# A change to a kernel

A Trainium2 kernel in raw Bass. Each change is traced through the code before it is run; then its result is given, and at the end why.

## The inputs

From the reference program:

~~~python
kernel_name = 'mk_macaron_d1_jaxref_r4_edfe48'
_drawn_inputs = setup_inputs
def setup_inputs(seed: int=0):
    np.random.seed(seed)
    _w = jnp.asarray
    def _L0_attn_setup():
        import jax, jax.numpy as jnp
        import numpy as np
        B, T, D = (2, 512, 256)
        H = 16
        HD = D // H
        WINDOW = 128
        N_GLOBAL = 1
        SCALE = 1.0 / np.sqrt(HD)
        def _attend_mask(T):
            idx = jnp.arange(T)
            dist = jnp.abs(idx[:, None] - idx[None, :])
            attend = dist <= WINDOW
            glb = idx < N_GLOBAL
            attend = attend | glb[:, None] | glb[None, :]
            return attend
        key = jax.random.key(seed)
        ks = jax.random.split(key, 5)
        scale_w = 1.0 / np.sqrt(D)
        return {'x': jax.random.normal(ks[0], (B, T, D), dtype=jnp.float32), 'Wq': jax.random.normal(ks[1], (D, D), dtype=jnp.float32) * scale_w, 'Wk': jax.random.normal(ks[2], (D, D), dtype=jnp.float32) * scale_w, 'Wv': jax.random.normal(ks[3], (D, D), dtype=jnp.float32) * scale_w, 'Wo': jax.random.normal(ks[4], (D, D), dtype=jnp.float32) * scale_w}
    _L0_attn_in = _L0_attn_setup()
    def _L0_ffn_setup():
        import jax, jax.numpy as jnp
        import numpy as np
        CAPACITY_FACTOR = 1.25
        key = jax.random.key(seed)
        ks = jax.random.split(key, 6)
        B, S, H, E = (4, 1024, 256, 8)
        scale = 1.0 / np.sqrt(H)
        return {'tokens': jax.random.normal(ks[0], (B, S, H), dtype=jnp.float32), 'gate_w': jax.random.normal(ks[1], (E, H), dtype=jnp.float32) * scale, 'w1': jax.random.normal(ks[2], (E, H, H), dtype=jnp.float32) * scale, 'b1': jax.random.normal(ks[3], (E, H), dtype=jnp.float32) * 0.01, 'w2': jax.random.normal(ks[4], (E, H, H), dtype=jnp.float32) * scale, 'b2': jax.random.normal(ks[5], (E, H), dtype=jnp.float32) * 0.01}
    _L0_ffn_in = _L0_ffn_setup()
    _d = {'L0_attn_x': _L0_attn_in['x'], 'L0_attn_Wq': _L0_attn_in['Wq'], 'L0_attn_Wk': _L0_attn_in['Wk'], 'L0_attn_Wv': _L0_attn_in['Wv'], 'L0_attn_Wo': _L0_attn_in['Wo'], 'L0_ffn_gate_w': _L0_ffn_in['gate_w'], 'L0_ffn_w1': _L0_ffn_in['w1'], 'L0_ffn_b1': _L0_ffn_in['b1'], 'L0_ffn_w2': _L0_ffn_in['w2'], 'L0_ffn_b2': _L0_ffn_in['b2']}
    _x0 = _d['L0_attn_x']
    _d['L0_attn_x'] = jax.random.normal(jax.random.fold_in(jax.random.key(seed), 1), (4, 2048, 256), dtype=_x0.dtype)
    del _x0
    return _d
def setup_inputs(seed=0):
    import zlib
    import numpy as np
    out = dict(_drawn_inputs(seed))
    spreads = {}
    factors = {}
    for name, (base, spread) in spreads.items():
        noise = np.random.default_rng([zlib.crc32(name.encode()), seed]).standard_normal(out[name].shape)
        drawn = base * np.exp(spread * noise) if base else spread * noise
        out[name] = jnp.asarray(drawn.astype(out[name].dtype))
    for name, factor in factors.items():
        out[name] = (out[name] * factor).astype(out[name].dtype)
    return out
~~~

## The kernel

This version passes the check below. Parts that the changes do not touch are left out, as marked.

~~~python
import concourse.bass as bass
from concourse import mybir
from contextlib import ExitStack
FP32 = mybir.dt.float32
BF16 = mybir.dt.bfloat16
I32 = mybir.dt.int32
ALU = mybir.AluOpType
ACT = mybir.ActivationFunctionType
AX = mybir.AxisListType
B, T, D = 4, 2048, 256
H, HD = 16, 16
E = 8
N = B * T
CAPACITY = int(1.25 * N / E)
EPS = 1e-5
LOGIT_SCALE = 0.25
WINDOW = 128
P = 128
NT = T // P
KC = D // P
HG = 4
NG = H // HG
SP = 32
VW = HD + 1
# ... lines 25 to 29 left out
C_IDENT = 0
# ... lines 31 to 36 left out
def build(nc, x, wqk, wback, wv, wo, gate, w1, b1, w2, b2, consts, x1, out):
    ctx = ExitStack()
    with ctx:
        def sb(name, shape, dt=FP32):
            return ctx.enter_context(nc.sbuf_tensor(name, shape, dt))
        q_stack = [sb(f"q_stack{i}", [P, HG, T], BF16) for i in range(2)]
        k_stack = [sb(f"k_stack{i}", [P, HG, T + 2 * WINDOW], BF16) for i in range(2)]
        xnT = sb("xnT", [P, KC, T])
        v_sb = sb("v_sb", [P, NT, H * VW + SP - VW])
        probs = sb("probs", [P, 4, HG, 3 * P])
# ... lines 47 to 53 stand in the diff
        wqk_sb = sb("wqk_sb", [P, NG, KC, P])
        wback_sb = sb("wback_sb", [P, NG, D])
        wv_sb = sb("wv_sb", [P, KC, D])
        wo_sb = sb("wo_sb", [P, KC, D])
        gate_sb = sb("gate_sb", [P, KC, E])
        con = sb("con", [P, C_END])
        ones = sb("ones", [P, P])
# ... lines 61 to 72 left out
        all_logits = sb("all_logits", [P, 2 * B * NT, E])
        logits = [all_logits[:, i * B * NT:(i + 1) * B * NT, :] for i in range(2)]
        stats = sb("stats", [P, 4, 6])
# ... lines 76 to 82 stand in the diff
        first_scaled = sb("first_scaled", [P, NG, SP])
        o0_norm = sb("o0_norm", [1, H, HD])
        flags_of = [sb(f"flags{i}", [1, E + 1], I32) for i in range(2)]
# ... lines 86 to 98 left out
        ident = con[:, C_IDENT:C_IDENT + P]
# ... lines 100 to 102 left out
        rank = con[:, C_RANK:C_RANK + E]
        v_heads = v_sb[:, :, 0:H * VW].rearrange("p t (h c) -> p t h c", c=VW)
        banks = [ctx.enter_context(nc.psum_tensor(f"bank{i}", [P, 512], FP32)) for i in range(8)]
        a_ring, b_ring, o_bank, misc = banks[0:3], banks[3:5], banks[5], banks[6:8]
# ... lines 107 to 112 stand in the diff
                 "piece1_ready", "piece2_ready", "piece3_ready", "stack0", "stack1", "stack2", "stack3",
                 "a_full", "a_free", "key0_ready", "max_piece", "max_rest", "max_stacked", "p0_diff",
# ... lines 115 to 121 left out
        S = sems
        def reset():
            nc.all_engine_barrier(sems_to_clear=range(min(nums), max(nums) + 1))
        def route(logits, flags):
# ... lines 126 to 133 left out
            with nc.Block() as block:
                @block.vector
                def _(dve):
                    done = [0]
                    def step(ins):
# ... lines 139 to 169 left out
                def _(act):
# ... lines 171 to 173 left out
                def _(pe):
# ... lines 175 to 178 left out
        def norm_tokens(load):
            with nc.Block() as block:
                @block.sync
                def _(sp):
                    load(sp)
                @block.vector
                def _(dve):
# ... lines 186 to 197 left out
                def _(pool):
# ... lines 199 to 205 left out
                def _(pe):
# ... lines 207 to 214 left out
                def _(act):
# ... lines 216 to 220 left out
        def experts(src, dst, flags):
# ... lines 222 to 231 left out
            with nc.Fori(0, N // 512) as c:
                norm_tokens(load=lambda sp: sp.dma_start(x_ring[0][:, :, :], chunk_of(src, c))
                            .then_inc(S["x_ring0"], 16))
                with nc.Fori(0, E) as e:
                    kept = nc.values_load(flags[0:1, bass.ds(e, 1)], min_val=0, max_val=1)
                    with nc.If(kept != 0):
                        with nc.Block() as block:
                            @block.sync
                            def _(sp):
# ... lines 241 to 246 left out
                            def _(pe):
# ... lines 248 to 262 left out
                            def _(act):
# ... lines 264 to 269 left out
                            def _(pool):
# ... lines 271 to 273 left out
                            def _(dve):
# ... lines 275 to 281 left out
                with nc.Block() as block:
                    @block.sync
                    def _(sp):
                        sp.dma_start(chunk_of(dst, c), x_ring[0][:, :, :]).then_inc(S["stored"], 16)
                        sp.wait_ge(S["stored"], 16)
                reset()
        LAG_B, LAG_PV = NT + 4, NT + 7
        LAG_TURN = LAG_PV + 4
# ... lines 290 to 301 left out
        def stages(nb, first):
            opens, begins, ends = {}, {}, {}
            def opening(step, quarter, *event):
                opens.setdefault(4 * step + quarter, []).append(event)
            def begin(step, quarter, *event):
# ... lines 307 to 323 stand in the diff
                    order.append((NT * NG * b - 20 + 4 * c if b else -16 + 2 * c, "EARLY", b, c))
                    late = NT * NG * (b + 1) + (24 if b < nb - 1 else LAG_TURN - 15) + 4 * c
                    order.append((late + 4, "LATE", b, c))
            order.sort(key=lambda item: item[0])
            for i, (step, phase, b, c) in enumerate(order):
                if phase == "EARLY":
                    end(step - 4 if b else -24, 0, "LOAD", i)
                else:
                    late = step - 4
                    end(late - 1, 0, "LOAD", i)
                    for p in range(2):
                        begin(late, 1, "TURN_ATTN", i, p)
                        opening(late, 2, "TURN_ATTN_IN", i, p)
# ... lines 337 to 344 stand in the diff
                    apart = 1 if t < 0 or 10 <= t % (NT * NG) < 44 else 2
                    for part in range(4):
                        begin(t, 1 + apart * part, "QK", n, c, part)
# ... lines 348 to 360 left out
            for b in range(nb):
# ... lines 362 to 373 left out
                for stage, t in enumerate((-5, -1, 3, 7, 11, 15, 23, 27, 31) if b else (1, 3, 5, 7, 9, 11, 23, 27, 31)):
                    for part in range(FIRST_PARTS[stage]):
                        begin(r + t, 3 + part // 2, "FIRST", b, stage, part)
                    late = (FIRST_PARTS[stage] + 1) // 2
                    opening(r + t, 3 + late, "FIRST_OUT" if stage == 2 else "FIRST_IN", b, stage)
                    if stage == 2:
                        end(r + t, 3 + late, "FIRST_IN", b, stage)
            if first:
# ... lines 382 to 388 stand in the diff
                end(last, ROUTE_OPS[1], "COUNT")
            return order, opens, begins, ends
# ... lines 391 to 400 stand in the diff
            steps = range(min(ends) // 4, max(max(opens), max(ends)) // 4 + 1)
            events = []
# ... lines 403 to 421 left out
            place, count, emptied, at = {}, [0, 0], [-1, -1], {}
            for now, event in enumerate(events):
# ... lines 424 to 433 left out
                elif kind in EMPTIED:
                    m, _ = place[(EMPTIED[kind],) + event[1:]]
                    assert emptied[m] is None, event
                    emptied[m] = now
            return order, events, place
# ... lines 439 to 445 stand in the diff
            for m in range(3):
                kept = [i for i in ring if i in late_index.values() and slot_of[i][0] == m]
                store_of.update({i: (S[f"stored{m}"], 16 * (n + 1)) for n, i in enumerate(kept)})
            def bank_of(*key):
                return misc[place[key][0]]
            def filled(*key):
                m, n = place[key]
                return S[f"misc_full{m}"], n + 1
            def emptied(*key):
                m, n = place[key]
                return S[f"misc_free{m}"], n + 1
            def claim(pe, *key):
                m, n = place[key]
                if n:
                    pe.wait_ge(S[f"misc_free{m}"], n)
            def full_sem(*key):
                return S[f"misc_full{place[key][0]}"]
            def free_sem(*key):
                return S[f"misc_free{place[key][0]}"]
# ... lines 465 to 468 left out
            def x_loaded(i):
# ... lines 470 to 472 left out
                return S[f"x_first{order[i][3]}"], 16
            def rows(array, i):
# ... lines 475 to 482 stand in the diff
                flat = xnT[:, :, :].rearrange("p k n -> p (k n)")
                wide = [flat[:, 112 * E * i:112 * E * i + tiles * E].rearrange("p (t e) -> p t e", e=E)
                        for i in range(4)]
                rows = [flat[:, 112 * (4 * E + i):112 * (4 * E + i) + tiles] for i in range(3)]
# ... lines 487 to 491 left out
            with nc.Block() as block:
                @block.sync
                def _(sp):
                    if first:
                        sp.dma_start(x_tiles(0), rows(dram, 0)).then_inc(S["x_first0"], 16)
                        for dst, src in (
# ... lines 498 to 500 left out
                            sp.dma_start(dst, src).then_inc(S["setup_in"], 16)
# ... lines 502 to 505 left out
                        for i in range(1, 4):
                            sp.dma_start(x_tiles(i), rows(dram, i)).then_inc(S[f"x_first{i}"], 16)
                        sp.dma_start(wo_sb[:, :, :], wo).then_inc(S["wo_in"], 16)
                    for kind, *n in events:
                        if kind == "LOAD":
                            i, = n
                            if i in slot_of:
# ... lines 513 to 521 stand in the diff
                        elif kind == "WBACK":
                            b, = n
                            if b:
                                sp.wait_ge(S["row_ready"], b)
# ... lines 526 to 529 left out
                        elif kind == "STACK":
                            g, c = n
                            i = 4 * g + c
                            if g >= 2:
                                sp.wait_ge(S["b_full"], HG * (NT * (g - 2) + min(4 * c + 5, NT)))
                            cols = slice(512 * c, 512 * (c + 1))
                            k_cols = slice(WINDOW + 512 * c, WINDOW + 512 * (c + 1))
                            for piece, ready in enumerate(("piece1_ready", "piece2_ready", "piece3_ready")):
                                sp.wait_ge(S[ready], i + 1)
                                for t in range(TERMS):
                                    at = slice(HD * t, HD * (t + 1))
# ... lines 541 to 546 left out
                        elif kind == "MAX":
                            g, = n
                            sp.wait_ge(S["max_piece"], 3 * g + 3)
# ... lines 550 to 552 left out
                        elif kind == "STORE":
                            i, = n
                            for p in range(2):
                                sp.wait_ge(*emptied("PROJECT", i, p))
                            sp.dma_start(rows(out, i), x_tiles(i)).then_inc(store_of[i][0], 16)
                    for m in range(3):
                        laps = [lap for s, lap in store_of.values() if s is S[f"stored{m}"]]
                        if laps:
                            sp.wait_ge(S[f"stored{m}"], max(laps))
                @block.tensor
                def _(pe):
                    if first:
                        pe.wait_ge(S["setup_in"], 16 * 7)
                        pe.wait_ge(S["pads_ready"], 1)
                        pe.wait_ge(S["k_ones"], 1)
# ... lines 568 to 574 stand in the diff
                                    last = pe.transpose(bank_of("XT", i, p)[:, (2 * k + t) * P:(2 * k + t + 1) * P],
                                                        xn[:, 2 * p + t, k * P:(k + 1) * P], ident)
# ... lines 577 to 592 stand in the diff
                            pe.wait_ge(S["attn_ready"], 4 * NG * b + 4 * (NG - 1) + c + 1)
                            if c == 0:
                                pe.wait_ge(S["first_row"], b + 1)
                            claim(pe, "TURN_ATTN", i, p)
# ... lines 597 to 601 left out
                            last.then_inc(full_sem("TURN_ATTN", i, p), 1)
                        elif kind == "PROJECT":
                            i, p, part = n
                            t, k = divmod(part, KC)
                            if part == 0:
                                pe.wait_ge(*emptied("TURN_ATTN", i, p))
                                if first and i == late_index[0, 0] and p == 0:
                                    pe.wait_ge(S["wo_in"], 16)
# ... lines 610 to 615 left out
                            if part == 3:
                                last.then_inc(full_sem("PROJECT", i, p), 1)
                        elif kind == "QK":
                            g, c, part = n
                            half, k = divmod(part, KC)
# ... lines 621 to 625 left out
                            for s in range(4):
                                at = 512 * c + 256 * half
# ... lines 628 to 632 left out
                                last.then_inc(full_sem("QK", g, c), 1)
                        elif kind == "VALUES":
# ... lines 635 to 639 left out
                            for s in range(4):
                                at = (2 * u + t) * P + SP * s
# ... lines 642 to 645 left out
                                last.then_inc(full_sem("VALUES", b, u), 1)
                        elif kind == "FIRST":
                            b, stage, part = n
                            m = bank_of("FIRST", b, stage)
                            if stage == 0:
                                pe.wait_ge(*emptied("XT", early_index[b, 0], 1))
                                claim(pe, "FIRST", b, stage)
                                for g in range(NG):
                                    for k in range(KC):
                                        for s in range(4):
                                            at = slice(SP * s, SP * (s + 1))
                                            last = pe.matmul(m[at, g:g + 1], wqk_sb[:, g, k, at], xnT[:, k, 0:1],
                                                             start=(k == 0), stop=(k == KC - 1))
                            elif stage == 1:
# ... lines 660 to 662 left out
                                for k in range(KC):
                                    for g in range(NG):
                                        for s in range(4):
                                            at = k * P + SP * s
# ... lines 667 to 669 left out
                            elif stage == 2:
                                half, k = divmod(part, KC)
# ... lines 672 to 675 left out
                                for g in range(4):
                                    at = 512 * g + 256 * half
# ... lines 678 to 717 left out
                                last.then_inc(full_sem("FIRST", b, stage), 1)
# ... lines 719 to 740 left out
                              .then_inc(full_sem("TURN_MAX", g), 1)
# ... lines 742 to 778 left out
                        elif kind == "COUNT":
                            pe.wait_ge(S["exp_ready"], HG * NT * NG * nb)
                            pe.wait_ge(S["route_step"], sum(ROUTE_OPS))
# ... lines 782 to 786 left out
                        elif kind == "TURN":
# ... lines 788 to 793 left out
                            last.then_inc(full_sem("TURN", n), 1)
                @block.scalar
                def _(act):
                    if first:
                        act.wait_ge(S["pads_ready"], 1)
                    for kind, *n in events:
                        if kind == "NORM":
# ... lines 801 to 811 stand in the diff
                            act.activation(turned(i)[:, :, 2 * P * p:2 * P * (p + 1)],
                                           bank_of("XT", i, p)[:, :].rearrange("p (k n) -> p k n", k=KC),
                                           ACT.Copy).then_inc(free_sem("XT", i, p), 1)
                        elif kind == "TURN_ATTN_IN":
                            i, p = n
                            _, _, b, c = order[i]
                            if c == 0 and p == 0:
                                act.wait_ge(S["peak_ready"], min(b + 2, nb))
                            act.wait_ge(*filled("TURN_ATTN", i, p))
                            act.activation(attnT[:, p, :, :],
                                           bank_of("TURN_ATTN", i, p)[:, :].rearrange("p (k n) -> p k n", k=KC),
                                           ACT.Copy).then_inc(free_sem("TURN_ATTN", i, p), 1)
                        elif kind == "PIECE1":
# ... lines 825 to 828 left out
                            act.wait_ge(*filled("QK", g, c))
                            act.activation(pieces[i % 2][:, 0, :], bank_of("QK", g, c)[:, :], ACT.Copy)\
                               .then_inc(S["piece1_ready"], 1)
                        elif kind == "PIECE2":
                            g, c = n
                            i = 4 * g + c
                            act.wait_ge(*emptied("QK", g, c))
# ... lines 836 to 842 left out
                                           ACT.Copy).then_inc(free_sem("VALUES", b, u), 1)
# ... lines 844 to 847 left out
                               .then_inc(free_sem("FIRST", b, 2), 1)
# ... lines 849 to 870 left out
                        elif kind == "K_ONES":
                            h, = n
                            act.activation(k_stack[1][KROWS:SROWS, h, :].rearrange("p (a b) -> p a b", b=P),
                                           ones[KROWS:SROWS, :].unsqueeze(1)
                                           .to_broadcast([SROWS - KROWS, (T + 2 * WINDOW) // P, P]),
                                           ACT.Copy).then_inc(S["k_ones1"], 1)
                        elif kind == "ROUTE" and n[1] == 1:
                            part, _ = n
                            _, wide, _ = route_view(part)
                            act.wait_ge(S["route_step"], ROUTE_OPS[0] * part + 2)
                            act.activation(wide[1], wide[0], ACT.Exp).then_inc(S["route_exp"], 1)
                        elif kind == "COPY_OUT":
                            n, = n
                            act.wait_ge(S["pv_done"], pv_count(4 * n + 3, 2))
                            if n:
                                act.wait_ge(*filled("TURN", n - 1))
                            act.activation(o_raw[:, :], o_bank[:, :], ACT.Copy).then_inc(S["o_copied"], 1)
                @block.gpsimd
                def _(pool):
# ... lines 890 to 892 left out
                    pool.memset(v_heads[:, :, :, HD], 1.0)
                    pool.memset(v_sb[:, :, H * VW:], 0.0).then_inc(S["v_pads"], 1)
# ... lines 895 to 914 stand in the diff
                            pool.wait_ge(S["piece2_ready"], i + 1)
                            pool.tensor_tensor(pieces[i % 2][:, 2, :], rest[:, :], pieces[i % 2][:, 1, :],
                                               ALU.subtract).then_inc(S["piece3_ready"], 1)
                        elif kind == "FIRST" and n[1] == 2 and n[2] == 0:
                            b, stage, part = n
                            pool.wait_ge(*filled("FIRST", b, 1))
# ... lines 921 to 935 left out
                        elif kind == "GLOB":
                            n, = n
                            g, quartet = divmod(n, 4)
                            pool.wait_ge(S["p0_ready"], g + 1)
                            if g % NG == 0 and quartet == 0:
                                pool.wait_ge(*emptied("FIRST", g // NG, 6))
                            if n:
                                pool.wait_ge(S["o_added"], n)
                            at = VW * HG * (g % NG)
                            pool.tensor_tensor(
# ... lines 946 to 949 left out
                                .to_broadcast([P, 4, HG, VW]), ALU.mult).then_inc(S["glob_ready"], 1)
                @block.vector
                def _(dve):
# ... lines 953 to 961 left out
                    for kind, *n in events:
                        if kind == "MOMENTS":
                            i, t = n
                            _, phase, b, c = order[i]
# ... lines 966 to 972 stand in the diff
                                dve.wait_ge(S["moments_ready"], 4 * i + t - 3)
                            dve.bn_stats(stats[:, t, :], x_tiles(i)[:, t, :]).then_inc(S["stats_ready"], 1)
                            dve.wait_ge(S["stats_ready"], 4 * i + t + 1)
                            dve.bn_aggr(mean_var[:, i % 2, t, :], stats[:, t, :]).then_inc(S["moments_ready"], 1)
                        elif kind == "ROUTE":
                            part, op = n
                            values, wide, rows = route_view(part)
                            tiles = ROUTE_TILES[part][1] - ROUTE_TILES[part][0]
                            spread = [r.unsqueeze(2).to_broadcast([P, tiles, E]) for r in rows]
                            ranks = rank.unsqueeze(1).to_broadcast([P, tiles, E])
# ... lines 983 to 990 stand in the diff
                            elif op == 2:
                                dve.wait_ge(S["route_exp"], part + 1)
                                last = dve.tensor_reduce(rows[1], wide[1], AX.X, ALU.add)
# ... lines 994 to 1012 left out
                            else:
                                at = slice(0, 64) if part == 0 and op == 17 else slice(64, 112) if part == 0 else slice(0, 16)
# ... lines 1015 to 1030 left out
                                wqk_sb[:, :, :, :].rearrange("p g k (x d h) -> p (g k x) d h", x=2, h=HG),
                                wqk_raw.rearrange("p (x h d) -> p x d h", h=HG, d=HD)).then_inc(S["wqk_ready"], 1)
                        elif kind == "GATE_IN":
# ... lines 1034 to 1042 stand in the diff
                            dve.wait_ge(*filled("PROJECT", i, p))
                            dve.tensor_tensor(x_tiles(i)[:, 2 * p:2 * p + 2, :],
                                              bank_of("PROJECT", i, p)[:, :].rearrange("p (t d) -> p t d", t=2),
                                              x_tiles(i)[:, 2 * p:2 * p + 2, :], ALU.add)\
                               .then_inc(free_sem("PROJECT", i, p), 1)
                        elif kind == "REST":
# ... lines 1049 to 1053 left out
                            dve.tensor_tensor(rest[:, :], bank_of("QK", g, c)[:, :], pieces[i % 2][:, 0, :],
                                              ALU.subtract).then_inc(free_sem("QK", g, c), 1)
                        elif kind == "FIRST_IN":
                            b, stage = n
                            m = bank_of("FIRST", b, stage)
                            done = free_sem("FIRST", b, stage)
                            if stage != 2:
                                dve.wait_ge(*filled("FIRST", b, stage))
# ... lines 1062 to 1120 left out
                        elif kind == "MAX":
# ... lines 1122 to 1126 left out
                            dve.wait_ge(*filled("TURN_MAX", g))
# ... lines 1128 to 1131 left out
                            dve.scalar_tensor_tensor(out=neg_rest[:, :], in0=top, scalar=-1.0,
                                                     in1=neg_max[0][:, :], op0=ALU.mult, op1=ALU.subtract)\
                               .then_inc(free_sem("TURN_MAX", g), 1)
                            dve.wait_ge(*emptied("TURN_MAX", g))
                            dve.tensor_copy(neg_max[1][:, :], neg_rest[:, :]).then_inc(S["max_piece"], 1)
                            dve.wait_ge(S["max_piece"], 3 * g + 2)
                            dve.tensor_tensor(neg_max[2][:, :], neg_rest[:, :], neg_max[1][:, :],
                                              ALU.subtract).then_inc(S["max_piece"], 1)
# ... lines 1140 to 1146 left out
                            dve.memset(p0_arg[0:1, 1, :], MASKED).then_inc(S["p0_arg_ready"], 1)
                        elif kind == "OUT":
# ... lines 1149 to 1155 stand in the diff
                            dve.wait_ge(S["glob_ready"], n + 1)
                            if n:
# ... lines 1158 to 1164 left out
                            dve.reciprocal(recip[:, :, :], o_add[:, :, :, HD]).then_inc(free_sem("TURN", n), 1)
                            dve.wait_ge(*emptied("TURN", n))
                            at = HG * HD * (g % NG)
# ... lines 1168 to 1197 left out
def constants():
# ... lines 1199 to 1211 left out
    for p in range(P):
        for g in range(NG):
            half, row = divmod(p, HG * HD)
# ... lines 1215 to 1255 left out
~~~

## The check

Each version is built for the chip and then run in the instruction-level simulator with its race detector on. The run must end, and the outputs must be finite and agree with the reference within bounds. A version can fail by a data race, a semaphore race, a deadlock, NaN or inf, wrong values, a read of memory that it has not written, or a refusal by the build. The simulator fills memory that was never written with NaN and refuses most reads of bytes that still belong to an earlier tile.

## Change 1, to the kernel above

~~~diff
--- before.py
+++ after.py
@@ -47,7 +47,15 @@
         attn = sb("attn", [P, NT, D])
         x_ring = [sb(f"x_ring{i}", [P, 4, D]) for i in range(3)]
         xn = sb("xn", [P, 4, D])
-        xn2T = sb("xn2T", [P, KC, 512])
+        wo_turned = sb("wo_turned", [P, KC, D])
+        gate_fold = sb("gate_fold", [P, KC, E])
+        gate_sum = sb("gate_sum", [P, E])
+        std_first = sb("std_first", [P, 2, NT])
+        neg_mean = sb("neg_mean", [P, 2, NT])
+        mean_move = sb("mean_move", [P, 4])
+        late_base = sb("late_base", [P, 2, 4, E])
+        late_raw = sb("late_raw", [P, 2, 4, E])
+        late_move = sb("late_move", [P, 4, E])
         attnT = sb("attnT", [P, 2, KC, 2 * P])
         pieces = [sb(f"pieces{i}", [P, 3, 512], BF16) for i in range(2)]
         rest = sb("rest", [P, 512])
@@ -76,7 +84,6 @@
         mean_var = sb("mean_var", [P, 2, 4, 2])
         var_eps = sb("var_eps", [P, 4])
         rstd = sb("rstd", [P, 2, 4])
-        neg_mean = sb("neg_mean", [P, 4])
         shift = sb("shift", [P, 2, 4])
         small = sb("small", [P, 64])
         uw = sb("uw", [P, KC, SP])
@@ -107,6 +114,7 @@
         names = ["setup_in", "wo_in", "x_first0", "x_first1", "x_first2", "x_first3", "x_ring0", "x_ring1", "x_ring2",
                  "wqk_ready", "pads_ready", "k_ones", "v_pads", "wback_in",
                  "stats_ready", "moments_ready", "eps_added", "rstd_ready", "shift_ready", "xn_ready",
+                 "base_ready", "move_ready", "moved", "fold_ready",
                  "misc_full0", "misc_full1", "misc_free0", "misc_free1",
                  "peak_ready", "peak0_ready", "sg_ready", "pg_ready", "pg_pads",
                  "row_copied", "row_recip", "row_ready", "first_row", "s0_ready",
@@ -307,17 +315,14 @@
                 begins.setdefault(4 * step + quarter, []).append(event)
             def end(step, quarter, *event):
                 ends.setdefault(4 * step + quarter, []).append(event)
-            def norm(i, step, gate, late):
+            def norm(i, step):
                 for t in range(4):
-                    end(step, 2 * t, "MOMENTS", i, t)
                     opening(step + 3, t, "NORM", i, t)
-                end(step + 1, 2, "RSTD", i)
                 for p in range(2):
                     begin(step + 4, 3, "XT", i, p)
                     opening(step + 5, 0, "XT_IN", i, p)
-                if gate:
-                    begin(step + 7, 2 + late, "GATE", i)
-                    opening(step + 7, 3 + late, "GATE_IN", i)
+                begin(step + 7, 2, "GATE", i)
+                opening(step + 7, 3, "GATE_IN", i)
             order = []
             for b in range(nb):
                 for c in range(4):
@@ -337,8 +342,15 @@
                         for part in range(4):
                             begin(late, 6 + 5 * p + part, "PROJECT", i, p, part)
                         opening(late, 10 + 5 * p, "PROJECT_IN", i, p)
+                    end(late, 1, "BASE", i)
+                    begin(late, 10, "GATE", i)
+                    opening(late, 11, "GATE_IN", i)
                     end(late + 4, 2, "STORE", i)
-                norm(i, step, first or phase == "LATE", int(phase == "LATE"))
+                for t in range(4):
+                    end(step, 2 * t, "MOMENTS", i, t)
+                end(step + 1, 2, "RSTD", i)
+                if phase == "EARLY":
+                    norm(i, step)
             for n in range(NG * nb):
                 for c in range(4):
                     t = NT * (n - 1) + 5 + 4 * c
@@ -382,7 +394,10 @@
                 end(-18, 1, "ORDER_HEADS")
                 for h in range(HG):
                     end(1 + 2 * h, 3, "K_ONES", h)
-                last = max(opens) // 4 + 1
+                for half in range(2):
+                    begin(2 + 4 * half, 3, "FOLD", half)
+                    opening(3 + 4 * half, 0, "FOLD_IN", half)
+                last = max(max(opens), max(ends)) // 4 + 1
                 for part, at in enumerate((NT * NG * nb + 1, last)):
                     for op in range(ROUTE_OPS[part]):
                         end(at, 4 * op + 3 if part == 0 else op, "ROUTE", part, op)
@@ -391,10 +406,10 @@
         ROUTE_OPS = (19, 18)
         ROUTE_TILES = ((0, 112), (112, 128))
         FIRST_PARTS = (1, 1, 4, 1, 1, 1, 1, 4, 1)
-        FILLS = ("XT", "TURN_ATTN", "PROJECT", "QK", "TURN_MAX", "TURN", "VALUES", "FIRST", "GATE")
+        FILLS = ("XT", "TURN_ATTN", "PROJECT", "QK", "TURN_MAX", "TURN", "VALUES", "FIRST", "GATE", "FOLD")
         PARTED = ("PROJECT", "QK", "VALUES", "FIRST")
         EMPTIED = {"XT_IN": "XT", "TURN_ATTN_IN": "TURN_ATTN", "PROJECT_IN": "PROJECT", "REST": "QK", "MAX": "TURN_MAX",
-                   "OUT": "TURN", "VALUES_IN": "VALUES", "FIRST_IN": "FIRST", "GATE_IN": "GATE"}
+                   "OUT": "TURN", "VALUES_IN": "VALUES", "FIRST_IN": "FIRST", "GATE_IN": "GATE", "FOLD_IN": "FOLD"}
         def schedule(nb, first):
             order, opens, begins, ends = stages(nb, first)
             items = NT * NG * nb
@@ -439,7 +454,9 @@
         def attend(nb, dram, batch_at, tiles_at, first):
             order, events, place = schedule(nb, first)
             late_index = {(b, c): i for i, (_, phase, b, c) in enumerate(order) if phase == "LATE"}
+            early = [i for i, (_, phase, b, c) in enumerate(order) if phase == "EARLY"]
             early_index = {(b, c): i for i, (_, phase, b, c) in enumerate(order) if phase == "EARLY"}
+            early_count = [sum(phase == "EARLY" for _, phase, _, _ in order[:i]) for i in range(len(order) + 1)]
             ring = [i for i, (_, phase, b, c) in enumerate(order) if phase == "LATE" or b > 0]
             slot_of = {i: (n % 3, n // 3) for n, i in enumerate(ring)}
             store_of = {}
@@ -475,8 +492,13 @@
                 _, _, b, c = order[i]
                 return array[batch_at(b), 512 * c:512 * (c + 1), :].rearrange("o (t p) d -> p (o t) d", p=P)
             def turned(i):
-                _, phase, b, c = order[i]
-                return xnT[:, :, 512 * c:512 * (c + 1)] if phase == "EARLY" else xn2T[:, :, :]
+                _, _, b, c = order[i]
+                return xnT[:, :, 512 * c:512 * (c + 1)]
+            def normed(i):
+                return S["xn_ready"], 4 * early_count[i + 1]
+            def late_at(i):
+                _, _, b, c = order[i]
+                return (4 * b + c) % 2
             def route_view(part):
                 first_tile, end_tile = ROUTE_TILES[part]
                 tiles = end_tile - first_tile
@@ -513,9 +535,11 @@
                                 m, lap = slot_of[i]
                                 if lap:
                                     before = ring[ring.index(i) - 3]
-                                    sp.wait_ge(S["xn_ready"], 4 * (before + 1))
                                     if before in store_of:
+                                        sp.wait_ge(S["moments_ready"], 4 * (before + 1))
                                         sp.wait_ge(*store_of[before])
+                                    else:
+                                        sp.wait_ge(*normed(before))
                                 sp.dma_start(x_tiles(i), rows(dram, i)).then_inc(S[f"x_ring{m}"], 16)
                             elif not first:
                                 sp.dma_start(x_tiles(i), rows(dram, i)).then_inc(S[f"x_first{i}"], 16)
@@ -568,7 +592,7 @@
                     for kind, *n in events:
                         if kind == "XT":
                             i, p = n
-                            pe.wait_ge(S["xn_ready"], 4 * i + 2 * p + 2)
+                            pe.wait_ge(S["xn_ready"], 4 * early_count[i] + 2 * p + 2)
                             claim(pe, "XT", i, p)
                             for k in range(KC):
                                 for t in range(2):
@@ -577,16 +601,46 @@
                             last.then_inc(full_sem("XT", i, p), 1)
                         elif kind == "GATE":
                             i, = n
-                            pe.wait_ge(*emptied("XT", i, 1))
+                            fresh = order[i][1] == "EARLY"
+                            if fresh:
+                                pe.wait_ge(*emptied("XT", i, 1))
+                            else:
+                                pe.wait_ge(*emptied("TURN_ATTN", i, 1))
+                                if first and i == late_index[0, 0]:
+                                    pe.wait_ge(*emptied("FOLD", 1))
                             claim(pe, "GATE", i)
                             for t in range(4):
                                 for k in range(KC):
                                     for s in range(4):
+                                        at = P * t + SP * s
+                                        tokens = turned(i)[:, k, at:at + SP] if fresh else \
+                                            attnT[:, t // 2, k, at % (2 * P):at % (2 * P) + SP]
                                         last = pe.matmul(
                                             bank_of("GATE", i)[SP * s:SP * (s + 1), E * t:E * (t + 1)],
-                                            turned(i)[:, k, P * t + SP * s:P * t + SP * (s + 1)], gate_sb[:, k, :],
+                                            tokens, gate_sb[:, k, :] if fresh else gate_fold[:, k, :],
                                             start=(k == 0), stop=(k == KC - 1))
                             last.then_inc(full_sem("GATE", i), 1)
+                        elif kind == "FOLD":
+                            half, = n
+                            if half == 0:
+                                pe.wait_ge(S["wo_in"], 16)
+                                claim(pe, "FOLD", half)
+                                for k in range(KC):
+                                    for f in range(KC):
+                                        last = pe.transpose(bank_of("FOLD", 0)[:, (KC * f + k) * P:(KC * f + k + 1) * P],
+                                                            wo_sb[:, k, P * f:P * (f + 1)], ident)
+                            else:
+                                pe.wait_ge(*emptied("FOLD", 0))
+                                claim(pe, "FOLD", half)
+                                for k in range(KC):
+                                    for f in range(KC):
+                                        pe.matmul(bank_of("FOLD", 1)[:, E * k:E * (k + 1)],
+                                                  wo_turned[:, f, P * k:P * (k + 1)], gate_sb[:, f, :],
+                                                  start=(f == 0), stop=(f == KC - 1))
+                                for f in range(KC):
+                                    last = pe.matmul(bank_of("FOLD", 1)[:, E * KC:E * (KC + 1)], ones[:, :],
+                                                     gate_sb[:, f, :], start=(f == 0), stop=(f == KC - 1))
+                            last.then_inc(full_sem("FOLD", half), 1)
                         elif kind == "TURN_ATTN":
                             i, p = n
                             _, _, b, c = order[i]
@@ -801,11 +855,24 @@
                             i, t = n
                             if t == 0:
                                 act.wait_ge(S["shift_ready"], i + 1)
-                                if i:
-                                    act.wait_ge(*filled("XT", i - 1, 1))
+                                if early_count[i]:
+                                    act.wait_ge(*filled("XT", early[early_count[i] - 1], 1))
                             act.activation(xn[:, t, :], x_tiles(i)[:, t, :], ACT.Identity,
                                            bias=shift[:, i % 2, t:t + 1], scale=rstd[:, i % 2, t:t + 1])\
                                .then_inc(S["xn_ready"], 1)
+                        elif kind == "FOLD_IN":
+                            half, = n
+                            act.wait_ge(*filled("FOLD", half))
+                            if half == 0:
+                                act.activation(wo_turned[:, :, :],
+                                               bank_of("FOLD", 0)[:, :].rearrange("p (k n) -> p k n", k=KC), ACT.Copy)\
+                                   .then_inc(free_sem("FOLD", 0), 1)
+                            else:
+                                act.activation(gate_sum[:, :], bank_of("FOLD", 1)[:, E * KC:E * (KC + 1)], ACT.Copy)\
+                                   .then_inc(S["fold_ready"], 1)
+                                act.activation(gate_fold[:, :, :], bank_of("FOLD", 1)[:, 0:E * KC]
+                                               .rearrange("p (k e) -> p k e", k=KC), ACT.Copy)\
+                                   .then_inc(free_sem("FOLD", 1), 1)
                         elif kind == "XT_IN":
                             i, p = n
                             act.wait_ge(*filled("XT", i, p))
@@ -895,20 +962,59 @@
                     for kind, *n in events:
                         if kind == "RSTD":
                             i, = n
+                            _, phase, b, c = order[i]
+                            tiles = slice(4 * c, 4 * c + 4)
                             pool.wait_ge(S["moments_ready"], 4 * i + 4)
                             if i:
                                 pool.wait_ge(S["shift_ready"], i)
-                            if i >= 2:
-                                pool.wait_ge(S["xn_ready"], 4 * (i - 1))
-                            pool.tensor_scalar(var_eps[:, :], mean_var[:, i % 2, :, 1], EPS, None, ALU.add)
-                            pool.tensor_scalar(neg_mean[:, :], mean_var[:, i % 2, :, 0], -1.0, None, ALU.mult)\
+                            if i >= 2 and order[i - 2][1] == "EARLY":
+                                pool.wait_ge(*normed(i - 2))
+                            pool.tensor_scalar(var_eps[:, :], mean_var[:, i % 2, :, 1], EPS, None, ALU.add)\
                                 .then_inc(S["eps_added"], 1)
                             pool.wait_ge(S["eps_added"], i + 1)
                             pool.tensor_tensor(rstd[:, i % 2, :], var_eps[:, :], neg_half[:, :], ALU.pow)\
                                 .then_inc(S["rstd_ready"], 1)
-                            pool.wait_ge(S["rstd_ready"], i + 1)
-                            pool.tensor_tensor(shift[:, i % 2, :], neg_mean[:, :], rstd[:, i % 2, :], ALU.mult)\
-                                .then_inc(S["shift_ready"], 1)
+                            if phase == "EARLY":
+                                if b >= 2:
+                                    pool.wait_ge(S["shift_ready"], late_index[b - 2, c] + 1)
+                                pool.tensor_scalar(neg_mean[:, b % 2, tiles], mean_var[:, i % 2, :, 0], -1.0, None,
+                                                   ALU.mult).then_inc(S["move_ready"], 1)
+                                pool.wait_ge(S["rstd_ready"], i + 1)
+                                pool.tensor_tensor(std_first[:, b % 2, tiles], var_eps[:, :], rstd[:, i % 2, :], ALU.mult)
+                                pool.wait_ge(S["move_ready"], i + 1)
+                                pool.tensor_tensor(shift[:, i % 2, :], neg_mean[:, b % 2, tiles], rstd[:, i % 2, :],
+                                                   ALU.mult).then_inc(S["shift_ready"], 1)
+                            else:
+                                late = i - early_count[i]
+                                pool.tensor_tensor(mean_move[:, :], mean_var[:, i % 2, :, 0], neg_mean[:, b % 2, tiles],
+                                                   ALU.add).then_inc(S["move_ready"], 1)
+                                pool.wait_ge(S["move_ready"], i + 1)
+                                pool.tensor_tensor(late_move[:, :, :],
+                                                   mean_move[:, :].unsqueeze(2).to_broadcast([P, 4, E]),
+                                                   gate_sum[:, :].unsqueeze(1).to_broadcast([P, 4, E]), ALU.mult)\
+                                    .then_inc(S["moved"], 1)
+                                pool.wait_ge(S["moved"], 2 * late + 1)
+                                pool.wait_ge(*emptied("GATE", i))
+                                pool.tensor_tensor(late_move[:, :, :], late_raw[:, late_at(i), :, :], late_move[:, :, :],
+                                                   ALU.subtract).then_inc(S["moved"], 1)
+                                pool.wait_ge(S["moved"], 2 * late + 2)
+                                pool.wait_ge(S["rstd_ready"], i + 1)
+                                pool.tensor_tensor(logits[1][:, tiles_at(b, c), :], late_move[:, :, :],
+                                                   rstd[:, i % 2, :].unsqueeze(2).to_broadcast([P, 4, E]), ALU.mult)\
+                                    .then_inc(S["shift_ready"], 1)
+                        elif kind == "BASE":
+                            i, = n
+                            _, _, b, c = order[i]
+                            pool.wait_ge(*emptied("GATE", early_index[b, c]))
+                            pool.wait_ge(S["shift_ready"], early_index[b, c] + 1)
+                            late = i - early_count[i]
+                            if late == 0 and first:
+                                pool.wait_ge(S["fold_ready"], 1)
+                            if late >= 2:
+                                pool.wait_ge(*emptied("GATE", late_index[divmod(late - 2, 4)]))
+                            pool.tensor_tensor(late_base[:, late_at(i), :, :], logits[0][:, tiles_at(b, c), :],
+                                               std_first[:, b % 2, 4 * c:4 * c + 4].unsqueeze(2).to_broadcast([P, 4, E]),
+                                               ALU.mult).then_inc(S["base_ready"], 1)
                         elif kind == "PIECE3":
                             g, c = n
                             i = 4 * g + c
@@ -966,7 +1072,7 @@
                             if t == 0 and phase == "EARLY":
                                 dve.wait_ge(*x_loaded(i))
                             if t == 0 and i >= 2:
-                                dve.wait_ge(S["xn_ready"], 4 * (i - 1))
+                                dve.wait_ge(S["shift_ready"], i - 1)
                             if phase == "LATE" and t % 2 == 0:
                                 dve.wait_ge(*emptied("PROJECT", i, t // 2))
                             if 4 * i + t >= 4:
@@ -983,8 +1089,8 @@
                             if part or op:
                                 dve.wait_ge(S["route_step"], ROUTE_OPS[0] * part + op)
                             if op == 0:
-                                if part:
-                                    dve.wait_ge(*emptied("GATE", len(order) - 1))
+                                known = late_index[nb - 1, 3] if part else late_index[nb - 2, 3]
+                                dve.wait_ge(S["shift_ready"], known + 1)
                                 last = dve.tensor_reduce(rows[0], values, AX.X, ALU.max)
                             elif op == 1:
                                 last = dve.tensor_tensor(wide[0], values, spread[0], ALU.subtract)
@@ -1034,9 +1140,18 @@
                             i, = n
                             _, phase, b, c = order[i]
                             dve.wait_ge(*filled("GATE", i))
-                            dve.tensor_copy(logits[int(phase == "LATE")][:, tiles_at(b, c), :],
-                                            bank_of("GATE", i)[:, 0:4 * E].rearrange("p (t e) -> p t e", e=E))\
-                               .then_inc(free_sem("GATE", i), 1)
+                            fresh = bank_of("GATE", i)[:, 0:4 * E].rearrange("p (t e) -> p t e", e=E)
+                            if phase == "EARLY":
+                                dve.tensor_copy(logits[0][:, tiles_at(b, c), :], fresh)\
+                                   .then_inc(free_sem("GATE", i), 1)
+                            else:
+                                late = i - early_count[i]
+                                dve.wait_ge(S["base_ready"], late + 1)
+                                if late >= 2:
+                                    dve.wait_ge(S["shift_ready"], late_index[divmod(late - 2, 4)] + 1)
+                                dve.tensor_tensor(late_raw[:, late_at(i), :, :], fresh,
+                                                  late_base[:, late_at(i), :, :], ALU.add)\
+                                   .then_inc(free_sem("GATE", i), 1)
                         elif kind == "PROJECT_IN":
                             i, p = n
                             dve.wait_ge(*x_loaded(i))
@@ -1149,7 +1264,7 @@
                             n, = n
                             g, quartet = divmod(n, 4)
                             if g == 0:
-                                dve.wait_ge(S["xn_ready"], 4 * (early_index[0, quartet] + 1))
+                                dve.wait_ge(*normed(early_index[0, quartet]))
                             elif g % NG == 0:
                                 dve.wait_ge(*filled("TURN_ATTN", late_index[g // NG - 1, quartet], 1))
                             dve.wait_ge(*filled("TURN", n))
~~~

### Trace

1. The diff, hunk by hunk.
 - SBUF: `xn2T` goes; `wo_turned`, `gate_fold`, `gate_sum`, `std_first`, `mean_move`, `late_base`, `late_raw`, `late_move` come; `neg_mean` grows to [P, 2, NT].
 - Semaphores: `base_ready`, `move_ready`, `moved`, `fold_ready`.
 - `stages`: `norm` only for EARLY; late GATE moves to `late` quarter 10, with BASE at quarter 1; FOLD is added; `last` also covers `ends`.
 - `FILLS`, `EMPTIED`: FOLD.
 - `attend`: `early`, `early_count`, `normed`, `late_at`; `turned` without phase.
 - SP: LOAD waits. PE: XT count, late GATE on `attnT` and `gate_fold`, FOLD. ACT: NORM guard, FOLD_IN. Pool: RSTD split, BASE. DVE: MOMENTS, ROUTE, GATE_IN, OUT waits.

2. Space. Removed: 4096 + 16 = 4112 bytes per partition. Added: 2048 + 64 + 32 + 128 + 128 + 16 + 256 + 256 + 128 = 3056. The total shrinks.

3. Algebra. Early logits are (x·G − m0·g)·rstd0, with g the column sums of G. BASE multiplies by `std_first` = `var_eps * rstd` = sqrt(var+eps), giving x·G − m0·g. Late GATE adds attn·(Wo·G). `mean_move` = m1 + (−m0), times `gate_sum`, is subtracted, and `rstd` scales the result. That equals ((x + attn·Wo)·G − m1·g)·rstd1, as wanted.

4. The fold. Transposing `wo_sb[:, k, P*f:P*(f+1)]` into columns `(KC*f+k)*P` and viewing as `(k n)` gives `wo_turned[j, f, P*k+d]`. With it stationary and `gate_sb[:, f, :]` moving, the output is the sum over j of Wo[d,j]G[j,e], for d in chunk k. The all-`ones` product puts the column sum on every partition. Is one bank safe for three groups? Each closes over f before the next `start`, and the Trainium skill's PSUM page says a start clears bits, not data. The fold closes. The memset of `ones` is in left-out lines; PE waits on `pads_ready` and `k_ones` at its start.

5. Order for nb = 4. Early steps are -16+2c, then 64b-20+4c; late steps are 92+4c, 156+4c, 220+4c, 272+4c. Indices: E0 0-3, E1 4-7, L0 8-11, E2 12-15, L1 16-19, E3 20-23, L2 24-27, L3 28-31. `i - early_count[i]` gives L0 8-8=0, L1 16-12=4, L2 24-16=8, L3 28-16=12. So `divmod(late-2, 4)` names the late chunk two before, and `late_at` equals late % 2.

6. `xn_ready` now counts four per EARLY only. E2 c=0 (i=12): XT waits for 4*8+2 = 34 and 36, NORM numbers 33..36. `normed(12)` = 36. NORM's `xn` reuse waits for `early[7]`, the previous user. For E0, `normed(q)` is 4(q+1), as before in OUT. These close.

7. `shift_ready` counts every i: EARLY by `shift`, LATE by the `logits[1]` write. RSTD i waits for `shift_ready` i, so the count is in order. MOMENTS i waits for i-1, meaning RSTD i-2 is complete; its `mean_var` readers were confirmed through `eps_added` and `move_ready`. In EARLY, is the `move_ready` target i+1 reached? Each RSTD of either phase adds one. Yes.

8. Does `std_first`, which has no increment, land before BASE reads it? The next pool instruction increments `shift_ready`, and BASE waits for `shift_ready` early+1. Each Q7 core takes its instructions in strict FIFO, as the Trainium skill's TensorE page states, and the partitions here are the same on both sides, so no core reads another's bytes. It closes.

9. Double buffers across b. E2 c overwrites `neg_mean[:, 0]` and `std_first[:, 0]` after `shift_ready` of L0 c, and L0 (92+4c) precedes E2 (108+4c). That count follows `emptied("GATE", i)`, which follows `base_ready`, so BASE has read. `rstd` and `shift` of slot i%2: an EARLY i-2 is awaited through `normed(i-2)`; a LATE i-2 reads `rstd` on pool before `shift_ready`.

10. Late scratch. `late_base` rewrite waits for GATE emptied two back, whose DVE add read it. `late_raw` rewrite waits for `shift_ready` of late-2, after its pool reader. `late_move`: `moved` reaches 2*late+1, then 2*late+2, and the next RSTD waits for the previous `shift_ready`. Pool touches only SBUF; DVE's GATE_IN has one PSUM input.

11. `attnT` gets a new PE reader. GATE waits for `emptied("TURN_ATTN", i, 1)`; PROJECT p=0, earlier on PE (quarter 6), waited for p=0. The next overwrite by ACT in `TURN_ATTN_IN` waits for `filled("TURN_ATTN")` of the next late chunk, issued on PE after this GATE. The skill says matmuls complete in program order, so the overwrite follows the reads. L0 c=0 also waits for FOLD 1, hence `gate_fold`; `gate_sum` reaches pool through `fold_ready`, awaited in the first BASE.

12. Ring loads. Late `before`: `moments_ready` 4*(before+1) covers the DVE reads and `store_of` covers the store; nothing normalises it now. Early `before`: `normed(before)`. Both close.

13. Deadlock on one late chunk, step s (28+64(b+1)-type values, e.g. 92): BASE 88.25, GATE 90.5, GATE_IN 90.75, MOMENTS 92-93.5, RSTD 93.5. GATE_IN waits for RSTD two late chunks back, eight steps earlier. BASE waits for a GATE_IN eight steps earlier. RSTD waits for its own GATE_IN, already ahead on DVE. FOLD 0 waits for `wo_in`, which SP issues before its event loop. No cycle appears.

14. Misc banks: is one free at each new begin? PROJECT p=0 ends at quarter 10, GATE begins at 10, GATE_IN is 11, PROJECT p=1 begins at 11. QK shares the two banks from quarter 5 of the late window. The lines that build the events (403-421) and the placement lines (424-433) are left out, so whether opens precede begins within a quarter cannot be settled. Claims wait on `misc_free`, so an accepted placement is ordered.

15. ROUTE part 0 reads 64 early tiles and 48 late tiles; it waits for `shift_ready` 28, L2 c=3, at step 233.5, before step 257. Part 1 waits for 32, and `last` now lies after that RSTD. Pool writes of `logits[1]` are thus ordered with DVE.

16. With `first` false, EARLY gates now run too, refreshing `logits[0]` for the new input; `gate_fold` and `gate_sum` persist from the first pass, and no FOLD is scheduled, matching `if first`.

17. No fault was found. The riskiest new access is PE's late read of `attnT` beside ACT's next `TURN_ATTN_IN`, closed by PE order and `act.wait_ge(*filled("TURN_ATTN", i, p))`. The remaining doubt is the unseen bank placement and slight rounding changes in routing. The forecast is a pass.

Verdict before the run: it passes the check (chance of passing: 79 in 100).

### Result

The version passed the check. It also gave the right result on a Trainium2 chip.

## Why change 1 passed

A near version deadlocked:

~~~text
DeadlockException: Deadlock detected!
simulate(): machine quiescent with 22 timeline(s) still parked — deadlock:
  Core 0: PL waits for DVE, DVE waits for PL.
  The program has branches, so an instruction said to be still to come may never run.
  Core 0: PL is stuck at I-24820 (EventSemaphore, just before kernel.py:972): moments_ready (Sem115) is 125 and must be >= 128. DVE I-28830 (BNStatsAggregate, kernel.py:1082) would add 1, but comes 3 instructions after I-28824, where DVE is stuck; 42 more instructions would 
~~~

From that version to this one:

~~~diff
--- before.py
+++ after.py
@@ -398,5 +398,5 @@
                     begin(2 + 4 * half, 3, "FOLD", half)
                     opening(3 + 4 * half, 0, "FOLD_IN", half)
-                last = max(opens) // 4 + 1
+                last = max(max(opens), max(ends)) // 4 + 1
                 for part, at in enumerate((NT * NG * nb + 1, last)):
                     for op in range(ROUTE_OPS[part]):
~~~

The easiest break is where the last routing pass is placed among DVE's events.

In `ROUTE` part 1, op 0 does `dve.wait_ge(S["shift_ready"], known + 1)` for the last late chunk, i = 31, so for 32. Pool makes that increment in `RSTD`, after `pool.wait_ge(S["moments_ready"], 4 * i + 4)`, which is 128. DVE's own `MOMENTS` supply those counts, so they must precede the `ROUTE` on DVE.

Chunk 31 has step 284 and `late` 280. Its `MOMENTS` fall at slots 1136, 1138, 1140 and 1142, and its `RSTD` at 1142. All of these are ends. Once the late `NORM` and `XT` openings are gone and `GATE_IN` has moved earlier, the last printed opening is `PROJECT_IN` at 1120 + 15 = 1135. So `max(opens) // 4 + 1` gives 284, and op 0 lands at 1136, behind `MOMENTS` t = 0 only.

The near run shows exactly that: `moments_ready` 125 (124 + 1), needed 128, Pool and DVE waiting on each other. The message does not name DVE's wait at I-28824, but the one line that differs moves only `ROUTE` part 1 and `COUNT`, and op 0 is the first of these on DVE.

With `max(max(opens), max(ends)) // 4 + 1`, 1142 gives at least 286, slot 1144, past all four `MOMENTS`. The rule comes from the code: an engine must issue what its own wait depends on before that wait. Before the change, the late `GATE_IN` at 1168 put `last` at 293 or later.

The trace in hindsight. Step 15 decided it: "`last` now lies after that RSTD". This is true, 286 or more against 285.5, but no slot was worked out, and step 17 named `attnT` as the riskiest access instead.

Step 13 is false in "GATE_IN waits for RSTD two late chunks back, eight steps earlier": step 92 is the first late chunk and has none two back, and for step 100 that `RSTD` is at 93.5 against 98.75, 5.25 steps earlier. Also false there is "BASE waits for a GATE_IN eight steps earlier": for step 100 it is 90.75 against 96.25, so 5.5. The order holds all the same. The step tried the first late chunk and left out the closing `ROUTE`, where the near version hung.

Step 14 rested on left-out placement lines. The pass settles that doubt and the rounding doubt for this run, and the chip result was right.

To carry over. When a change removes or moves the late openings that set a schedule's end, recompute where the closing events land, and check that each event their waits depend on comes earlier on the same engine.
